# A change to a kernel

A Trainium2 kernel in raw Bass. Each change is traced through the code before it is run; then its result is given, and at the end why.

## The inputs

From the reference program:

~~~python
kernel_name = 'mk_hybrid_d1_jaxref_r8_6e7c26'
~~~

The reference program's inputs, by name, type and shape:

~~~text
L0_attn_a_x: float32 [32, 256, 128]
L0_attn_a_Wq: float32 [128, 128]
L0_attn_a_bq: float32 [128]
L0_attn_a_Wk: float32 [128, 128]
L0_attn_a_bk: float32 [128]
L0_attn_a_Wv: float32 [128, 128]
L0_attn_a_bv: float32 [128]
L0_attn_a_Wo: float32 [128, 128]
L0_attn_a_bo: float32 [128]
L0_attn_b_w_q: float32 [128, 128]
L0_attn_b_s_q: float32 []
L0_attn_b_b_q: float32 [128]
L0_attn_b_w_k: float32 [128, 128]
L0_attn_b_s_k: float32 []
L0_attn_b_b_k: float32 [128]
L0_attn_b_w_v: float32 [128, 128]
L0_attn_b_s_v: float32 []
L0_attn_b_b_v: float32 [128]
L0_attn_b_w_o: float32 [128, 128]
L0_attn_b_s_o: float32 []
L0_attn_b_b_o: float32 [128]
L0_ffn_W: float32 [128, 128]
L0_ffn_b: float32 [128]
L0_ffn_lora_down: float32 [4, 100]
L0_ffn_lora_up: float32 [50, 4]
L0_ffn_down_aux: float32 [100, 128]
L0_ffn_up_aux: float32 [128, 50]
~~~

## The kernel

This version passes the check below.

~~~python
import concourse.bass as bass
from concourse import mybir
from contextlib import ExitStack
TURNS, HALF = 64, 32
T, C, H, D = 256, 128, 16, 8
TT = T // 128
PARTS = 3
ROW0 = 28
KMAX = ROW0 + PARTS * PARTS * D
KALL = KMAX + 2
STACKS = 16 * (1 + PARTS)
PARTS_OUT = 16 * (1 + PARTS)
LN_EPS = 1e-5
FIRST, LAST = -6, TURNS + 3
SETUP_STEP = FIRST + 2
UNROLL = 4
SEGMENTS = [(FIRST, 12, False), (6, 16, True), (22, 15, False), (37, 20, True), (57, 11, False)]
assert SEGMENTS[-1][0] + SEGMENTS[-1][1] - 1 == LAST
PE_AT = {"x1T": 1, "xnT": 1, "q": 4, "mrow": 5, "k": 8, "z": 9, "y0": 12, "y1": 13, "v": 15}
ACT_AT = {"x1T": 1, "xnT": 2, "o_sb": 3, "mrow": 5, "xn_0": 12, "xn_1": 13, "v": 15}
DVE_AT = {"mxp1": 0, "st2_1": 1, "mxp2": 2, "aggr2": 3, "st1_0": 4, "st1_1": 5, "aggr1": 6, "x2_0": 10, "x2_1": 10,
          "recip": 12, "x1": 14, "st2_0": 15}
QK_OUT_AT = [{(0, 0): 4, (0, 1): 6, (0, 2): 7, (1, 0): 8, (1, 1): 9, (1, 2): 10},
             {(0, 0): 4, (0, 1): 6, (1, 0): 8, (1, 1): 10}]
QUADS_AT = {0: 6, 1: 10, 2: 14, 3: 18}
POOL_ORDER = ["x1b", "xb", "splits", "norm", "rstd", "rope"]
SP_ORDER = ["stacks", "sums", "parts", "rows", "reciprocals"]
ST_BANK = [0, 1, 2] * 5 + [1]
ST_BEFORE = [max(j for j in range(-H, h) if ST_BANK[j % H] == ST_BANK[h]) for h in range(H)]
class Step:
    def __init__(self, c, i=None):
        self.c, self.i = c, i
    def has(self, off):
        return 0 <= self.c + off < TURNS
    def second(self, off):
        return self.c + off >= HALF
    def ring(self, off, size):
        return (self.c + off) % size
    def lin(self, per, off, extra=0):
        base = per * (self.c + off) + extra
        return base if self.i is None else self.i * (UNROLL * per) + base
def reach(eng, sem, n, per, off, extra=0):
    if per * (n.c + off) + extra > 0:
        eng.wait_ge(sem, n.lin(per, off, extra))
def reach_all(eng, n, *targets):
    values = [(sem, n.lin(per, off, extra)) for sem, per, off, extra in targets if per * (n.c + off) + extra > 0]
    if n.i is not None:
        values = [(sem, eng.to_reg(value)) for sem, value in values]
    for sem, value in values:
        eng.wait_ge(sem, value)
def steps(eng, body):
    for first, count, looped in SEGMENTS:
        if looped:
            with eng.Fori(0, count // UNROLL) as i:
                for u in range(UNROLL):
                    body(Step(first + u, i))
        else:
            for c in range(first, first + count):
                body(Step(c))
PACKS = {
    "pack_first": [("ident", 128, 128), ("wqT0", 128, 128), ("wkT0", 128, 128), ("cols0", 128, 3), ("cols1", 128, 3),
                   ("lo_downT", 100, 4), ("aux_down", 100, 128), ("lo_upT", 4, 50), ("aux_upT", 50, 128),
                   ("wfT", 128, 128)],
    "pack_second": [("cos_t", 128, 512), ("sin_t", 128, 512), ("wqT1", 128, 128), ("wkT1", 128, 128)]
                   + [(f"{w}{a}{r}", 128, 128) for a in range(2)
                      for w, r in (("wvT", ""), ("woT", ""), ("woP", 0), ("woP", 1))],
    "pack_rows": [("bo0", 128, 128), ("bo1", 128, 128), ("bf", 128, 128), ("scal", 128, 4)],
}
def build(nc, io, out):
    F32, BF16 = mybir.dt.float32, mybir.dt.bfloat16
    ALU, ACT, AX = mybir.AluOpType, mybir.ActivationFunctionType, mybir.AxisListType.X
    ctx = ExitStack()
    with ctx:
        def sb(name, shape, dt=F32):
            return ctx.enter_context(nc.sbuf_tensor(name, shape, dt))
        def sem(name):
            return ctx.enter_context(nc.semaphore(name))
        mid = nc.dram_tensor("mid", [HALF, T, C], F32, kind="Internal").ap()
        q_dram = nc.dram_tensor("q_dram", [2, PARTS, D, H, T], BF16, kind="Internal").ap()
        k_dram = nc.dram_tensor("k_dram", [2, D, PARTS, H, T], BF16, kind="Internal").ap()
        rsum_dram = nc.dram_tensor("rsum_dram", [128, 32], F32, kind="Internal").ap()
        packed = {}
        for name, fields in PACKS.items():
            tile = sb(name, [128, sum(width for _, _, width in fields)])
            at = 0
            for field, rows, width in fields:
                packed[field] = tile[0:rows, at:at + width]
                at += width
            packed[name] = tile[:, :]
        ident, wfT = packed["ident"], packed["wfT"]
        cos_t, sin_t = (packed[f].rearrange("p (w t) -> p w t", w=2) for f in ("cos_t", "sin_t"))
        wqT, wkT, wvT, woT, cols, bo_rows = ([packed[f"{f}{a}"] for a in range(2)]
                                             for f in ("wqT", "wkT", "wvT", "woT", "cols", "bo"))
        woP = [[packed[f"woP{a}{r}"] for r in range(2)] for a in range(2)]
        bf_rows, scal = packed["bf"], packed["scal"]
        lo_downT, aux_down, lo_upT, aux_upT = (packed[f] for f in ("lo_downT", "aux_down", "lo_upT", "aux_upT"))
        bv_rep = sb("bv_rep", [128, 2, 128])
        lo1 = sb("lo1", [4, 128])
        lo2 = sb("lo2", [50, 128])
        half_neg = sb("half_neg", [128, 2 * TT])
        eps = sb("eps", [128, 2 * TT])
        minus_one = sb("minus_one", [128, TT])
        averages = sb("averages", [128, 128])
        xa = sb("xa", [128, 2, 2, TT, C])
        xr = sb("xr", [128, 2, 2, TT, C])
        x2 = sb("x2", [128, 2, 2, TT, C])
        xn = sb("xn", [128, TT, C])
        xnT = sb("xnT", [128, 4, T])
        qk_raw = sb("qk_raw", [128, 2, T])
        qk_swap = sb("qk_swap", [128, 2, T])
        qk_cos = sb("qk_cos", [128, 2, T])
        qk = sb("qk", [128, 2, 2, T])
        rest = sb("rest", [128, 2, T])
        part = sb("part", [128, 2, 2, PARTS, T], BF16)
        qs = sb("qs", [KALL, 4, H, T], BF16)
        ks = sb("ks", [KALL, 4, H, T], BF16)
        mx = sb("mx", [128, 2, TT, H])
        mxp = sb("mxp", [128, TT, 128], BF16)
        mrow = sb("mrow", [2 * H, 2, T], BF16)
        ident_bf = sb("ident_bf", [128, 128], BF16)
        vpad = sb("vpad", [128, 4, TT, 2, 8, 32])
        pt = sb("pt", [128, 4, 4, TT, T])
        o_sb = sb("o_sb", [128, 2, 2, T])
        rs = sb("rs", [128, 32])
        rinv = sb("rinv", [128, 32])
        rb = sb("rb", [128, 2, T])
        ctxn = sb("ctxn", [128, 2, T])
        xb = sb("xb", [128, TT, C])
        x1 = sb("x1", [128, TT, C])
        x1b = sb("x1b", [128, TT, C])
        x1T = sb("x1T", [128, T])
        stat = sb("stat", [128, 2 * TT, 6])
        mv = sb("mv", [128, 2 * TT, 2])
        ve = sb("ve", [128, 2 * TT])
        rstd = sb("rstd", [128, 2 * TT])
        nm1 = sb("nm1", [128, TT])
        mr1 = sb("mr1", [128, TT])
        ps_st = ctx.enter_context(nc.psum_tensor("ps_st", [128, 3, TT, T], F32))
        ps_mx = ctx.enter_context(nc.psum_tensor("ps_mx", [128, 2, TT, T], F32))
        ps_pv = ctx.enter_context(nc.psum_tensor("ps_pv", [128, 2, T], F32))
        ps_small = ctx.enter_context(nc.psum_tensor("ps_small", [128, 2, 512], F32))
        first_in, consts_in, fill_in = sem("first_in"), sem("consts_in"), sem("fill_in")
        setup_pe, setup_dve, setup_pool = sem("setup_pe"), sem("setup_dve"), sem("setup_pool")
        zeros_ok = sem("zeros_ok")
        xa_in = sem("xa_in")
        xr_in = sem("xr_in")
        x2_out = sem("x2_out")
        parts_out = sem("parts_out")
        stacks_in = sem("stacks_in")
        mrows_in = sem("mrows_in")
        rsum_in = sem("rsum_in")
        rinv_out = sem("rinv_out")
        rb_in = sem("rb_in")
        aggr1, aggr2 = sem("aggr1"), sem("aggr2")
        stats1, stats2, mr1_ok, xn_ok = sem("stats1"), sem("stats2"), sem("mr1_ok"), sem("xn_ok")
        ve_ok, nm1_ok, rstd_ok = sem("ve_ok"), sem("nm1_ok"), sem("rstd_ok")
        xnT_ps, xnT_ok = sem("xnT_ps"), sem("xnT_ok")
        q_ps, k_ps, q_ok, k_ok = sem("q_ps"), sem("k_ps"), sem("q_ok"), sem("k_ok")
        rope_a, rope_ok = sem("rope_a"), sem("rope_ok")
        rest_ok, parts_ok = sem("rest_ok"), sem("parts_ok")
        v_ps, v_ok = sem("v_ps"), sem("v_ok")
        mx_ps = sem("mx_ps")
        mx_ok = sem("mx_ok")
        mxp1_ok, mxp_ok, mrow_ps, mrow_ok = sem("mxp1_ok"), sem("mxp_ok"), sem("mrow_ps"), sem("mrow_ok")
        st_ps = sem("st_ps")
        exp_ok = sem("exp_ok")
        pv_ps = sem("pv_ps")
        o_ok, rinv_ok, norm_ok = sem("o_ok"), sem("rinv_ok"), sem("norm_ok")
        y_ps, xb_ok, x1_ok, x1b_ok = sem("y_ps"), sem("xb_ok"), sem("x1_ok"), sem("x1b_ok")
        x1T_ps, x1T_ok = sem("x1T_ps"), sem("x1T_ok")
        z_ps, x2_ok = sem("z_ps"), sem("x2_ok")
        SMALL = {"x1T": (-3, x1T_ok, 0), "mrow": (1, mrow_ok, 0), "k": (5, k_ok, 0), "y": (-2, x1_ok, 0),
                 "xnT": (5, xnT_ok, 1), "q": (5, q_ok, 1), "z": (-3, x2_ok, 1), "v": (2, v_ok, 1)}
        ORDER = [[name for name in SMALL if SMALL[name][2] == bank] for bank in range(2)]
        def small(name):
            return ps_small[:, SMALL[name][2]]
        def small_bank_free(eng, n, name):
            order = ORDER[SMALL[name][2]]
            for at in range(order.index(name) - 1, -3 * len(order), -1):
                off, reader, _ = SMALL[order[at % len(order)]]
                off += at // len(order)
                if n.has(off):
                    return reach(eng, reader, n, 1, off + 1)
        block = ctx.enter_context(nc.Block())
        SETUP_DVE = 6
        N_CONST = 16 * (len(PACKS) - 1)
        N_FIXED = 22
        def pair_of(tensor, n, off):
            view = tensor.rearrange("(g two) (i p) c -> p g two i c", two=2, p=128)
            base = (n.c + off) // 2 % (HALF // 2)
            if n.i is None:
                return view[:, base]
            return view[:, bass.ds(n.i * (UNROLL // 2) + base, 1)].rearrange("p g two i c -> p (g two) i c")
        @block.sync
        def _(sp):
            sp.dma_start(xa[:, 0], pair_of(io["x"], Step(FIRST), -FIRST)).then_inc(xa_in, 16)
            sp.dma_start(packed["pack_first"], io["pack_first"]).then_inc(first_in, 16)
            sp.dma_start(packed["pack_second"], io["pack_second"]).then_inc(consts_in, 16)
            sp.dma_start(packed["pack_rows"], io["pack_rows"].partition_broadcast(128)).then_inc(consts_in, 16)
            sp.dma_start(ks[KMAX:KALL], io["ones"].partition_broadcast(KALL - KMAX)
                         .unsqueeze(1).broadcast_to((KALL - KMAX, 4, H * T))).then_inc(fill_in, 16)
            def load_x(n, off, to, done):
                sp.dma_start(to[:, (n.c + off) // 2 % 2], pair_of(mid if n.second(off) else io["x"], n, off)
                             ).then_inc(done, 16)
            def step(n, job):
                if job == "parts" and n.has(4):
                    reach_all(sp, n, (parts_ok, 1, 5, 0), (stacks_in, STACKS, 3, 0))
                    sp.dma_start(q_dram[n.ring(4, 2)].rearrange("s d h t -> (d h) s t"), part[:, n.ring(4, 2), 0]
                                 ).then_inc(parts_out, 16)
                    for a in range(PARTS):
                        sp.dma_start(k_dram[n.ring(4, 2), :, a], part[:, n.ring(4, 2), 1, a]).then_inc(parts_out, 16)
                if job == "rows":
                    load_xa, load_xr = n.c % 2 and n.has(7), n.c % 2 == 0 and n.has(0)
                    waits = []
                    if n.has(1):
                        waits += [(mrows_in, 16, 1, 0), (mrow_ok, 1, 2, 0)]
                    if load_xa:
                        waits += [(xa_in, 8, 7, 0), (xn_ok, 1, 5, 0)]
                        if n.second(7):
                            waits += [(x2_out, 8, 9 - HALF, 0)]
                    if load_xr:
                        waits += [(xr_in, 8, 0, 0), (xb_ok, 1, -2, 0)]
                    reach_all(sp, n, *waits)
                    if n.has(1):
                        sp.dma_start(qs[KMAX:KALL, n.ring(1, 4)], mrow[:, n.ring(1, 2)]).then_inc(mrows_in, 16)
                    if load_xa:
                        load_x(n, 7, xa, xa_in)
                    if load_xr:
                        load_x(n, 0, xr, xr_in)
                if job == "sums":
                    store = n.c % 2 and n.has(-4)
                    waits = []
                    if n.has(-1):
                        waits += [(rsum_in, 32, -1, 0), (o_ok, 1, 0, 0), (rinv_ok, 1, -1, 0)]
                    if store:
                        waits += [(x2_out, 8, -5, 0), (x2_ok, 1, -3, 0)]
                    reach_all(sp, n, *waits)
                    if n.has(-1):
                        for i in range(2):
                            sp.dma_start(rs[64 * i:64 * i + 64, :], o_sb[16 + i:128:32, n.ring(-1, 2)]
                                         ).then_inc(rsum_in, 16)
                    if store:
                        sp.dma_start(pair_of(out if n.second(-4) else mid, n, -5), x2[:, (n.c - 5) // 2 % 2]
                                     ).then_inc(x2_out, 16)
                if job == "stacks" and n.has(3):
                    reach_all(sp, n,
                              (parts_out, PARTS_OUT, 4, 0),
                              (stacks_in, STACKS, 3, 0),
                              (st_ps, 16, 0, 0))
                    q_rows = q_dram[n.ring(3, 2)].rearrange("s d h t -> (s d) (h t)")
                    sp.dma_start(qs[ROW0:KMAX, n.ring(3, 4)],
                                 q_rows.unsqueeze(1).broadcast_to((PARTS * D, PARTS, H * T))).then_inc(stacks_in, 16)
                    k_rows = k_dram[n.ring(3, 2)].rearrange("d s h t -> (d s) (h t)")
                    for a in range(PARTS):
                        sp.dma_start(ks[ROW0 + a * PARTS * D:ROW0 + (a + 1) * PARTS * D, n.ring(3, 4)], k_rows
                                     ).then_inc(stacks_in, 16)
                if job == "reciprocals" and n.has(-1):
                    reach_all(sp, n, (rinv_ok, 1, 0, 0), (rb_in, 32, -1, 0))
                    sp.dma_start(rsum_dram, rinv[:, :]).then_inc(rinv_out, 16)
                    reach_all(sp, n, (rinv_out, 16, 0, 0), (norm_ok, 1, -1, 0))
                    back = rsum_dram.rearrange("(i j c) n -> i j (c n)", i=2, j=4)
                    for i in range(2):
                        sp.dma_start(rb[i:128:2], back[i].unsqueeze(1).broadcast_to((4, 16, 512))
                                     ).then_inc(rb_in, 16)
            def all_jobs(n):
                for job in SP_ORDER:
                    step(n, job)
            steps(sp, all_jobs)
            sp.wait_ge(x2_out, 8 * TURNS)
        @block.gpsimd
        def _(pool):
            fixed = [(half_neg[:, :], -0.5), (eps[:, :], LN_EPS), (minus_one[:, :], -1.0), (averages[:, :], 1.0 / C), (mxp[:, :, :], 0.0),
                     (vpad[:, :, :, :, :, :], 0.0)]
            fixed += [(vpad[:, ring, s, i, :, 16 + i:32:2], 1.0)
                      for i in range(2) for ring in range(4) for s in range(TT)]
            assert len(fixed) == N_FIXED
            for done, (place, value) in enumerate(fixed):
                nc.gpsimd.memset(place, value).then_inc(setup_pool, 1)
                pool.wait_ge(setup_pool, done + 1)
            def step(n, job):
                if job == "splits" and n.has(4):
                    now, to = qk[:, n.ring(4, 2)], part[:, n.ring(4, 2)]
                    if n.second(4):
                        reach(pool, k_ok, n, 1, 5)
                        reach(pool, parts_out, n, PARTS_OUT, 3)
                    else:
                        reach(pool, rope_ok, n, 1, 5)
                    reach(pool, parts_ok, n, 1, 4)
                    nc.gpsimd.tensor_tensor(to[:, :, 1], now, to[:, :, 0], ALU.subtract)
                    nc.gpsimd.tensor_tensor(rest[:, :, :], now, to[:, :, 0], ALU.subtract).then_inc(rest_ok, 1)
                    reach(pool, rest_ok, n, 1, 5)
                    nc.gpsimd.tensor_tensor(to[:, :, 2], rest[:, :, :], to[:, :, 1], ALU.subtract).then_inc(parts_ok, 1)
                if job == "rstd" and (n.has(6) or n.has(-3)):
                    low, high = (0 if n.has(-3) else TT), (2 * TT if n.has(6) else TT)
                    both = slice(low, high)
                    if n.has(-3):
                        reach(pool, aggr2, n, 1, -2)
                        reach(pool, x2_ok, n, 1, -3)
                    if n.has(6):
                        reach(pool, aggr1, n, 1, 7)
                        reach(pool, xn_ok, n, 1, 6)
                    nc.gpsimd.tensor_tensor(ve[:, both], mv[:, both, 1], eps[:, both], ALU.add).then_inc(ve_ok, 1)
                    reach(pool, ve_ok, n, 1, 7)
                    nc.gpsimd.tensor_tensor(rstd[:, both], ve[:, both], half_neg[:, both], ALU.pow).then_inc(rstd_ok, 1)
                    if n.has(6):
                        nc.gpsimd.tensor_tensor(nm1[:, :], mv[:, TT:2 * TT, 0], minus_one[:, :], ALU.mult
                                                ).then_inc(nm1_ok, 1)
                        reach(pool, rstd_ok, n, 1, 7)
                        reach(pool, nm1_ok, n, 1, 7)
                        nc.gpsimd.tensor_tensor(mr1[:, :], nm1[:, :], rstd[:, TT:2 * TT], ALU.mult).then_inc(mr1_ok, 1)
                if job == "norm" and n.has(-2):
                    reach(pool, rb_in, n, 32, -1)
                    reach(pool, y_ps, n, 1, -2)
                    nc.gpsimd.tensor_tensor(ctxn[:, :, :], o_sb[:, n.ring(-2, 2)], rb[:, :, :], ALU.mult
                                            ).then_inc(norm_ok, 1)
                if job == "xb" and n.has(-2):
                    if n.c % 2 == 0:
                        reach(pool, xr_in, n, 8, 0)
                    reach(pool, x1_ok, n, 1, -2)
                    bias = bo_rows[int(n.second(-2))].unsqueeze(1).broadcast_to((128, TT, C))
                    nc.gpsimd.tensor_tensor(xb[:, :, :], xr[:, (n.c - 2) // 2 % 2, n.c % 2], bias, ALU.add
                                            ).then_inc(xb_ok, 1)
                if job == "x1b" and n.has(-3):
                    reach(pool, x1_ok, n, 1, -2)
                    reach(pool, x2_ok, n, 1, -3)
                    nc.gpsimd.tensor_tensor(x1b[:, :, :], x1[:, :, :],
                                            bf_rows.unsqueeze(1).broadcast_to((128, TT, C)), ALU.add
                                            ).then_inc(x1b_ok, 1)
                if job == "rope" and n.has(5) and not n.second(5):
                    reach(pool, k_ok, n, 1, 6)
                    nc.gpsimd.tensor_tensor(qk_cos[:, :, :], qk_raw[:, :, :], cos_t, ALU.mult)
                    nc.gpsimd.tensor_tensor(qk_swap[:, :, :], qk_swap[:, :, :], sin_t, ALU.mult).then_inc(rope_a, 1)
                    reach(pool, rope_a, n, 1, 6)
                    nc.gpsimd.tensor_tensor(qk[:, n.ring(5, 2)], qk_cos[:, :, :], qk_swap[:, :, :], ALU.add)
                    reach(pool, parts_out, n, PARTS_OUT, 4)
                    nc.gpsimd.tensor_tensor(part[:, n.ring(5, 2), :, 0], qk_cos[:, :, :], qk_swap[:, :, :], ALU.add
                                            ).then_inc(rope_ok, 1)
            def all_jobs(n):
                if n.c == FIRST + 1:
                    pool.wait_ge(consts_in, N_CONST)
                if n.c == 0 and n.i is None:
                    pool.wait_ge(setup_dve, SETUP_DVE)
                for job in POOL_ORDER:
                    step(n, job)
            steps(pool, all_jobs)
        @block.scalar
        def _(act):
            act.wait_ge(first_in, 16)
            act.wait_ge(setup_pool, N_FIXED)
            def qk_out(n, w, lot):
                src = small("qk"[w])[:, 0:T]
                if n.second(5):
                    to = part[:, n.ring(5, 2), w, 0] if lot == 1 else qk[:, n.ring(5, 2), w]
                    return nc.scalar.activation(to, src, ACT.Identity, scale=scal[:, w:w + 1],
                                                bias=cols[1][:, w:w + 1])
                if lot == 0:
                    return nc.scalar.activation(qk_raw[:, w], src, ACT.Identity, bias=cols[0][:, w:w + 1])
                to, of = (slice(0, 64), slice(64, 128)) if lot == 1 else (slice(64, 128), slice(0, 64))
                return nc.scalar.activation(qk_swap[to, w], src[of], ACT.Identity, bias=cols[0][of, w:w + 1])
            def step(n):
                for h in range(H):
                    if n.has(0):
                        u = h // 4
                        act.wait_ge(st_ps, n.lin(16, 0, h + 1))
                        if h % 4 == 0:
                            reach(act, pv_ps, n, 4, -1, u + 1)
                        nc.scalar.activation(pt[:, u, h % 4], ps_st[:, ST_BANK[h]], ACT.Exp,
                                             scale=float(D) ** -0.5).then_inc(exp_ok, 1)
                    if h == ACT_AT["xnT"] and n.has(5):
                        reach(act, xnT_ps, n, 1, 6)
                        reach(act, v_ps, n, 1, 2)
                        nc.scalar.activation(xnT[:, n.ring(5, 4)], small("xnT")[:, 0:T], ACT.Copy
                                             ).then_inc(xnT_ok, 1)
                    if h == ACT_AT["mrow"] and n.has(1):
                        reach(act, mrow_ps, n, 1, 2)
                        reach(act, mrows_in, n, 16, 0)
                        nc.scalar.activation(mrow[:, n.ring(1, 2)], small("mrow")[0:2 * H, 0:T], ACT.Copy
                                             ).then_inc(mrow_ok, 1)
                    if h == ACT_AT["o_sb"] and n.has(-1):
                        reach(act, pv_ps, n, 4, 0)
                        reach(act, norm_ok, n, 1, -2)
                        nc.scalar.activation(o_sb[:, n.ring(-1, 2)], ps_pv[:, :, :], ACT.Copy).then_inc(o_ok, 1)
                    for (w, lot), at in QK_OUT_AT[n.second(5)].items():
                        if h != at or not n.has(5):
                            continue
                        if lot == 0:
                            reach(act, (q_ps, k_ps)[w], n, 1, 6)
                        if (w, lot) == (0, 0):
                            if n.second(5):
                                reach(act, parts_ok, n, 1, 4)
                            else:
                                reach(act, rope_ok, n, 1, 5)
                        if n.second(5) and (w, lot) == (0, 1):
                            reach(act, parts_out, n, PARTS_OUT, 4)
                        last = qk_out(n, w, lot)
                        if (w, lot + 1) not in QK_OUT_AT[n.second(5)]:
                            last.then_inc((q_ok, k_ok)[w], 1)
                    for i in range(TT):
                        if h == ACT_AT[f"xn_{i}"] and n.has(6):
                            if i == 0:
                                reach(act, mr1_ok, n, 1, 7)
                                reach(act, xnT_ps, n, 1, 6)
                            last = nc.scalar.activation(xn[:, i], xa[:, (n.c + 6) // 2 % 2, n.c % 2, i],
                                                        ACT.Identity, scale=rstd[:, TT + i:TT + i + 1], bias=mr1[:, i:i + 1])
                            if i == 1:
                                last.then_inc(xn_ok, 1)
                    if h == ACT_AT["x1T"] and n.has(-3):
                        reach(act, x1T_ps, n, 1, -2)
                        reach(act, z_ps, n, 1, -3)
                        nc.scalar.activation(x1T[:, :], small("x1T")[:, 0:T], ACT.Copy).then_inc(x1T_ok, 1)
                    if h == ACT_AT["v"] and n.has(2):
                        reach(act, v_ps, n, 1, 3)
                        reach(act, pv_ps, n, 4, -1)
                        scale = scal[:, 2:3] if n.second(2) else 1.0
                        src = small("v")[:, 0:TT * C].rearrange("p (s i h d) -> p s i h d", s=TT, i=2, h=8)
                        for i in range(2):
                            last = nc.scalar.activation(vpad[:, n.ring(2, 4), :, i, :, i:16:2], src[:, :, i],
                                                        ACT.Identity, scale=scale)
                        last.then_inc(v_ok, 1)
            steps(act, step)
        @block.vector
        def _(dve):
            def setup():
                dve.wait_ge(consts_in, N_CONST)
                dve.wait_ge(setup_pool, N_FIXED)
                dve.wait_ge(setup_pe, 1)
                nc.vector.tensor_copy(lo1[:, :], ps_pv[0:4, 0, 0:128]).then_inc(setup_dve, 1)
                nc.vector.tensor_copy(ident_bf[:, :], ident)
                for a in range(2):
                    nc.vector.tensor_copy(bv_rep[:, a], cols[a][:, 2:3].broadcast_to((128, 128)))
                dve.wait_ge(setup_pe, 2)
                nc.vector.tensor_copy(lo2[:, :], ps_pv[0:50, 0, 0:128]).then_inc(setup_dve, 1)
                dve.wait_ge(setup_pe, 3)
                nc.vector.tensor_tensor(wfT, ps_pv[:, 0, 0:128], wfT, ALU.add).then_inc(setup_dve, 1)
                dve.wait_ge(setup_pe, 4)
                nc.vector.tensor_tensor(bo_rows[0], ps_pv[:, 0, 0:128], bo_rows[0], ALU.add).then_inc(setup_dve, 1)
                nc.vector.scalar_tensor_tensor(bo_rows[1], ps_pv[:, 0, 128:256], scal[:, 3:4], bo_rows[1],
                                               ALU.mult, ALU.add).then_inc(setup_dve, 1)
                nc.vector.tensor_tensor(wfT, wfT, ps_pv[:, 1, 0:128], ALU.subtract).then_inc(setup_dve, 1)
                nc.vector.memset(qs[0:ROW0], 0.0).then_inc(zeros_ok, 1)
                nc.vector.memset(ks[0:ROW0], 0.0).then_inc(zeros_ok, 1)
            def statistics(x, row, done, tile):
                last = nc.vector.bn_stats(stat[:, row + tile, :], x[:, tile, :])
                if tile == TT - 1:
                    last.then_inc(done, 1)
            def variance(row, done):
                for i in range(TT):
                    last = nc.vector.bn_aggr(mv[:, row + i, :], stat[:, row + i, :])
                last.then_inc(done, 1)
            def tiles(bank):
                return bank[:, 0:TT * C].rearrange("p (i c) -> p i c", i=TT)
            def step(n):
                if n.c == SETUP_STEP:
                    setup()
                xa_now = xa[:, (n.c + 6) // 2 % 2, n.c % 2]
                for h in range(H):
                    if h == DVE_AT["aggr1"] and n.has(6):
                        reach(dve, stats1, n, 1, 7)
                        reach(dve, mr1_ok, n, 1, 6)
                    if h == DVE_AT["aggr2"] and n.has(-3):
                        reach(dve, stats2, n, 1, -2)
                        reach(dve, rstd_ok, n, 1, 6)
                    if h == DVE_AT["st1_0"] and n.has(6):
                        reach(dve, aggr1, n, 1, 6)
                    if h == DVE_AT["st2_0"] and n.has(-2):
                        reach(dve, aggr2, n, 1, -2)
                    if n.has(2):
                        if h == 0:
                            reach(dve, mxp_ok, n, 1, 1)
                        dve.wait_ge(mx_ps, n.lin(16, 2, h + 1))
                        nc.vector.tensor_reduce(mx[:, n.ring(2, 2), :, h], ps_mx[:, h % 2], AX, ALU.max,
                                                negate=True).then_inc(mx_ok, 1)
                    if h == DVE_AT["mxp1"] and n.has(1):
                        reach(dve, mx_ok, n, 16, 2)
                        reach(dve, mrow_ps, n, 1, 1)
                        nc.vector.tensor_copy(mxp[:, :, 0:H], mx[:, n.ring(1, 2)]).then_inc(mxp1_ok, 1)
                    if h == DVE_AT["mxp2"] and n.has(1):
                        reach(dve, mxp1_ok, n, 1, 2)
                        nc.vector.tensor_tensor(mxp[:, :, H:2 * H], mx[:, n.ring(1, 2)], mxp[:, :, 0:H], ALU.subtract
                                                ).then_inc(mxp_ok, 1)
                    if h == DVE_AT["aggr2"] and n.has(-3):
                        variance(0, aggr2)
                    for i in range(TT):
                        if h == DVE_AT[f"st1_{i}"] and n.has(6):
                            if i == 0 and n.c % 2 == 0:
                                reach(dve, xa_in, n, 8, 8)
                            statistics(xa_now, TT, stats1, i)
                    if h == DVE_AT["aggr1"] and n.has(6):
                        variance(TT, aggr1)
                    if h == DVE_AT["recip"] and n.has(-1):
                        reach(dve, rsum_in, n, 32, 0)
                        reach(dve, rinv_out, n, 16, -1)
                        nc.vector.reciprocal(rinv[:, :], rs[:, :]).then_inc(rinv_ok, 1)
                    if h == DVE_AT["x1"] and n.has(-2):
                        reach(dve, y_ps, n, 1, -1)
                        reach(dve, xb_ok, n, 1, -1)
                        reach(dve, x1b_ok, n, 1, -2)
                        reach(dve, x1T_ps, n, 1, -2)
                        y = tiles(small("y"))
                        if n.second(-2):
                            nc.vector.scalar_tensor_tensor(x1[:, :, :], y, scal[:, 3:4], xb[:, :, :],
                                                           ALU.mult, ALU.add).then_inc(x1_ok, 1)
                        else:
                            nc.vector.tensor_tensor(x1[:, :, :], y, xb[:, :, :], ALU.add).then_inc(x1_ok, 1)
                    if h == DVE_AT["st2_0"] and n.has(-2):
                        reach(dve, x1_ok, n, 1, -1)
                        statistics(x1, 0, stats2, 0)
                    if h == DVE_AT["st2_1"] and n.has(-3):
                        statistics(x1, 0, stats2, 1)
                    for i in range(TT):
                        if h == DVE_AT[f"x2_{i}"] and n.has(-3):
                            if i == 0:
                                reach(dve, rstd_ok, n, 1, 7)
                                reach(dve, x1b_ok, n, 1, -2)
                                reach(dve, z_ps, n, 1, -2)
                                if n.c % 2:
                                    reach(dve, x2_out, n, 8, -5)
                            last = nc.vector.scalar_tensor_tensor(
                                x2[:, (n.c - 3) // 2 % 2, (n.c - 3) % 2, i], tiles(small("z"))[:, i],
                                rstd[:, i:i + 1], x1b[:, i], ALU.mult, ALU.add)
                            if i == 1:
                                last.then_inc(x2_ok, 1)
            steps(dve, step)
        @block.tensor
        def _(pe):
            mm = nc.tensor.matmul
            pe.wait_ge(first_in, 16)
            def setup():
                pe.wait_ge(consts_in, N_CONST)
                mm(ps_pv[0:4, 0, 0:128], lo_downT, aux_down, start=True, stop=True).then_inc(setup_pe, 1)
                pe.wait_ge(setup_dve, 1)
                mm(ps_pv[0:50, 0, 0:128], lo_upT, lo1[:, :], start=True, stop=True).then_inc(setup_pe, 1)
                pe.wait_ge(setup_dve, 2)
                mm(ps_pv[:, 0, 0:128], lo2[:, :], aux_upT, start=True, stop=True).then_inc(setup_pe, 1)
                pe.wait_ge(setup_dve, 3)
                pe.wait_ge(setup_pool, N_FIXED)
                for a in range(2):
                    mm(ps_pv[:, 0, a * 128:a * 128 + 128], bv_rep[:, a], woT[a], start=True, stop=True)
                mm(ps_pv[:, 1, 0:128], averages[:, :], wfT, start=True, stop=True).then_inc(setup_pe, 1)
                pe.wait_ge(setup_dve, SETUP_DVE)
                pe.wait_ge(fill_in, 16)
            def key_major_scores(n, h):
                if h == 0:
                    reach(pe, mrows_in, n, 16, 1)
                reach(pe, exp_ok, n, 16, 0, ST_BEFORE[h] + 1)
                r = n.ring(0, 4)
                for s in range(TT):
                    last = mm(ps_st[:, ST_BANK[h], s], ks[0:KALL, r, h, s * 128:s * 128 + 128],
                              qs[0:KALL, r, h, :], start=True, stop=True)
                last.then_inc(st_ps, 1)
            def token_major_scores(n, h):
                if h == 0 and n.c == -2:
                    pe.wait_ge(zeros_ok, 2)
                if h == 0:
                    reach(pe, stacks_in, n, STACKS, 3)
                r = n.ring(2, 4)
                reach(pe, mx_ok, n, 16, 2, h - 1)
                for i in range(TT):
                    last = mm(ps_mx[:, h % 2, i], qs[0:KMAX, r, h, i * 128:i * 128 + 128],
                              ks[0:KMAX, r, h, :], start=True, stop=True)
                last.then_inc(mx_ps, 1)
            def times_v(n, off, u):
                i, r = u % 2, u // 2
                reach(pe, exp_ok, n, 16, off, 4 * u + 4)
                if u == 0:
                    reach(pe, v_ok, n, 1, off + 1)
                    reach(pe, o_ok, n, 1, off)
                for s in range(TT):
                    for j in range(4):
                        last = mm(ps_pv[32 * j:32 * j + 32, r], vpad[:, n.ring(off, 4), s, i, r * 4 + j, :],
                                  pt[:, u, j, s], start=(i == 0 and s == 0), stop=(i == 1 and s == 1))
                last.then_inc(pv_ps, 1)
            def small_product(n, name, pieces):
                off = SMALL[name][0]
                if not n.has(off):
                    return
                bank, a = small(name), int(n.second(off))
                if 0 in pieces:
                    small_bank_free(pe, n, name)
                if name == "xnT":
                    if 0 in pieces:
                        reach(pe, xn_ok, n, 1, 6)
                    for i in pieces:
                        last = nc.tensor.transpose(bank[:, i * 128:i * 128 + 128], xn[:, i], ident)
                    done = xnT_ps
                if name == "mrow":
                    if 0 in pieces:
                        reach(pe, mxp_ok, n, 1, 2)
                    for i in pieces:
                        last = mm(bank[:, i * 128:i * 128 + 128], mxp[:, i], ident_bf[:, :], start=True, stop=True)
                    done = mrow_ps
                if name == "q":
                    reach(pe, xnT_ok, n, 1, 6)
                    last = mm(bank[:, 0:T], wqT[a], xnT[:, n.ring(5, 4)], start=True, stop=True)
                    done = q_ps
                if name == "k":
                    last = mm(bank[:, 0:T], wkT[a], xnT[:, n.ring(5, 4)], start=True, stop=True)
                    done = k_ps
                if name == "x1T":
                    if 0 in pieces:
                        reach(pe, x1_ok, n, 1, -2)
                    for i in pieces:
                        last = nc.tensor.transpose(bank[:, i * 128:i * 128 + 128], x1[:, i], ident)
                    done = x1T_ps
                if name == "y":
                    if 0 in pieces:
                        reach(pe, norm_ok, n, 1, -1)
                    for i in pieces:
                        for r in range(2):
                            last = mm(bank[:, i * C:i * C + C], ctxn[:, r, i * 128:i * 128 + 128], woP[a][r],
                                      start=(r == 0), stop=(r == 1))
                    done = y_ps
                if name == "v":
                    for i in pieces:
                        last = mm(bank[:, i * C:i * C + C], xnT[:, n.ring(2, 4), i * 128:i * 128 + 128], wvT[a],
                                  start=True, stop=True)
                    done = v_ps
                if name == "z":
                    if 0 in pieces:
                        reach(pe, x1T_ok, n, 1, -2)
                    for i in pieces:
                        last = mm(bank[:, i * C:i * C + C], x1T[:, i * 128:i * 128 + 128], wfT,
                                  start=True, stop=True)
                    done = z_ps
                if 1 in pieces:
                    last.then_inc(done, 1)
            small_at = [("y", (0,), PE_AT["y0"]), ("y", (1,), PE_AT["y1"])]
            small_at += [(name, (0, 1), PE_AT[name]) for name in ("q", "k", "z", "xnT", "mrow", "x1T", "v")]
            def step(n):
                if n.c == SETUP_STEP:
                    setup()
                for h in range(H):
                    if n.has(0):
                        key_major_scores(n, h)
                    for name, pieces, at in small_at:
                        if h == at:
                            small_product(n, name, pieces)
                    if n.has(2):
                        token_major_scores(n, h)
                    for u, at in QUADS_AT.items():
                        if h == at % H and n.has(-(at // H)):
                            times_v(n, -(at // H), u)
            steps(pe, step)
def kernel(**inputs):
    import numpy as np
    import concourse.bacc as bacc
    from concourse.bass_utils import run_bass_kernel_spmd
    g = {k: np.asarray(v) for k, v in inputs.items()}
    a, b, f = "L0_attn_a_", "L0_attn_b_", "L0_ffn_"
    names = [(a + "Wq", a + "Wk", a + "Wv", a + "Wo", a + "bq", a + "bk", a + "bv", a + "bo"),
             (b + "w_q", b + "w_k", b + "w_v", b + "w_o", b + "b_q", b + "b_k", b + "b_v", b + "b_o")]
    qk_order = np.array([8 * h + d for d in range(8) for h in range(16)])
    head = lambda i, r, j: 4 * (2 * r + i) + j
    v_order = np.array([8 * head(i, r, j) + d for i in range(2) for r in range(2) for j in range(4) for d in range(8)])
    inv_freq = (1.0 / 10000.0 ** (np.arange(0, 8, 2, dtype=np.float32) / 8)).astype(np.float32)
    angle = np.arange(256, dtype=np.float32)[None, :] * inv_freq[:, None]
    cos_t = np.repeat(np.cos(angle), 16, axis=0)
    sin_t = np.repeat(np.sin(angle), 16, axis=0)
    cos_t = np.concatenate([cos_t, cos_t]).astype(np.float32)
    sin_t = np.concatenate([-sin_t, sin_t]).astype(np.float32)
    fields = {
        "ident": np.eye(128, dtype=np.float32),
        "cos_t": np.concatenate([cos_t, cos_t], axis=1), "sin_t": np.concatenate([sin_t, sin_t], axis=1),
        "wfT": g[f + "W"].T, "lo_downT": g[f + "lora_down"].T, "aux_down": g[f + "down_aux"],
        "lo_upT": g[f + "lora_up"].T, "aux_upT": g[f + "up_aux"].T, "bf": g[f + "b"],
        "scal": np.stack([g[b + "s_q"], g[b + "s_k"], g[b + "s_v"], g[b + "s_o"]]).reshape(4),
    }
    for n, (wq, wk, wv, wo, bq, bk, bv, bo) in enumerate(names):
        fields[f"wqT{n}"] = g[wq][qk_order].T
        fields[f"wkT{n}"] = g[wk][qk_order].T
        fields[f"wvT{n}"] = g[wv][v_order].T
        fields[f"woT{n}"] = g[wo].T
        fields[f"cols{n}"] = np.stack([g[bq][qk_order], g[bk][qk_order], g[bv]], axis=1)
        fields[f"bo{n}"] = g[bo]
        for r in range(2):
            padded = np.zeros((128, 128), np.float32)
            for i in range(2):
                for j in range(4):
                    padded[32 * j + i:32 * j + 16:2] = g[wo].T[8 * head(i, r, j):8 * head(i, r, j) + 8]
            fields[f"woP{n}{r}"] = padded
    arrays = {"x": g[a + "x"],
              "ones": np.ones(H * T).astype(mybir.dt.np(mybir.dt.bfloat16))}
    for name, pack in PACKS.items():
        if name == "pack_rows":
            arrays[name] = np.concatenate([fields[field] for field, _, _ in pack])
            continue
        tile = np.zeros((128, sum(width for _, _, width in pack)), np.float32)
        at = 0
        for field, rows, width in pack:
            tile[0:rows, at:at + width] = fields[field]
            at += width
        arrays[name] = tile
    arrays = {f"in_{k}": np.ascontiguousarray(v) for k, v in arrays.items()}
    nc = bacc.Bacc("TRN2", target_bir_lowering=False, num_devices=1)
    io = {k[3:]: nc.dram_tensor(k, v.shape, mybir.dt.from_np(v.dtype), kind="ExternalInput").ap()
          for k, v in arrays.items()}
    out = nc.dram_tensor("out", (32, 256, 128), mybir.dt.float32, kind="ExternalOutput").ap()
    build(nc, io, out)
    r = run_bass_kernel_spmd(nc, [arrays], core_ids=[0])
    return r.results[0]["out"]
~~~

## The check

Each version is built for the chip and then run in the instruction-level simulator with its race detector on. The run must end, and the outputs must be finite and agree with the reference within bounds. A version can fail by a data race, a semaphore race, a deadlock, NaN or inf, wrong values, a read of memory that it has not written, or a refusal by the build. The simulator fills memory that was never written with NaN and refuses most reads of bytes that still belong to an earlier tile.

## Change 1, to the kernel above

~~~diff
--- before.py
+++ after.py
@@ -11,6 +11,7 @@
 STACKS = 16 * (1 + PARTS)
 PARTS_OUT = 16 * (1 + PARTS)
 LN_EPS = 1e-5
+COPIES = 2
 FIRST, LAST = -6, TURNS + 3
 SETUP_STEP = FIRST + 2
 UNROLL = 4
@@ -18,12 +19,13 @@
 assert SEGMENTS[-1][0] + SEGMENTS[-1][1] - 1 == LAST
 PE_AT = {"x1T": 1, "xnT": 1, "q": 4, "mrow": 5, "k": 8, "z": 9, "y0": 12, "y1": 13, "v": 15}
 ACT_AT = {"x1T": 1, "xnT": 2, "o_sb": 3, "mrow": 5, "xn_0": 12, "xn_1": 13, "v": 15}
-DVE_AT = {"mxp1": 0, "st2_1": 1, "mxp2": 2, "aggr2": 3, "st1_0": 4, "st1_1": 5, "aggr1": 6, "x2_0": 10, "x2_1": 10,
+DVE_AT = {"st2_1": 1, "aggr2": 3, "st1_0": 4, "st1_1": 5, "aggr1": 6, "x2_0": 10, "x2_1": 10,
           "recip": 12, "x1": 14, "st2_0": 15}
 QK_OUT_AT = [{(0, 0): 4, (0, 1): 6, (0, 2): 7, (1, 0): 8, (1, 1): 9, (1, 2): 10},
              {(0, 0): 4, (0, 1): 6, (1, 0): 8, (1, 1): 10}]
 QUADS_AT = {0: 6, 1: 10, 2: 14, 3: 18}
-POOL_ORDER = ["x1b", "xb", "splits", "norm", "rstd", "rope"]
+POOL_ORDER = ["x1b", "xb", "mxp", "splits", "norm", "rstd", "rope"]
+POOL_LAST = ["x1b", "xb", "rstd", "norm"]
 SP_ORDER = ["stacks", "sums", "parts", "rows", "reciprocals"]
 ST_BANK = [0, 1, 2] * 5 + [1]
 ST_BEFORE = [max(j for j in range(-H, h) if ST_BANK[j % H] == ST_BANK[h]) for h in range(H)]
@@ -78,7 +80,7 @@
         mid = nc.dram_tensor("mid", [HALF, T, C], F32, kind="Internal").ap()
         q_dram = nc.dram_tensor("q_dram", [2, PARTS, D, H, T], BF16, kind="Internal").ap()
         k_dram = nc.dram_tensor("k_dram", [2, D, PARTS, H, T], BF16, kind="Internal").ap()
-        rsum_dram = nc.dram_tensor("rsum_dram", [128, 32], F32, kind="Internal").ap()
+        rsum_dram = nc.dram_tensor("rsum_dram", [8, COPIES, 16, 32], F32, kind="Internal").ap()
         packed = {}
         for name, fields in PACKS.items():
             tile = sb(name, [128, sum(width for _, _, width in fields)])
@@ -101,6 +103,7 @@
         eps = sb("eps", [128, 2 * TT])
         minus_one = sb("minus_one", [128, TT])
         averages = sb("averages", [128, 128])
+        warm = sb("warm", [128, 1])
         xa = sb("xa", [128, 2, 2, TT, C])
         xr = sb("xr", [128, 2, 2, TT, C])
         x2 = sb("x2", [128, 2, 2, TT, C])
@@ -141,7 +144,7 @@
         ps_small = ctx.enter_context(nc.psum_tensor("ps_small", [128, 2, 512], F32))
         first_in, consts_in, fill_in = sem("first_in"), sem("consts_in"), sem("fill_in")
         setup_pe, setup_dve, setup_pool = sem("setup_pe"), sem("setup_dve"), sem("setup_pool")
-        zeros_ok = sem("zeros_ok")
+        vpad_in = sem("vpad_in")
         xa_in = sem("xa_in")
         xr_in = sem("xr_in")
         x2_out = sem("x2_out")
@@ -184,7 +187,7 @@
         block = ctx.enter_context(nc.Block())
         SETUP_DVE = 6
         N_CONST = 16 * (len(PACKS) - 1)
-        N_FIXED = 22
+        N_FIXED = 5
         def pair_of(tensor, n, off):
             view = tensor.rearrange("(g two) (i p) c -> p g two i c", two=2, p=128)
             base = (n.c + off) // 2 % (HALF // 2)
@@ -199,6 +202,12 @@
             sp.dma_start(packed["pack_rows"], io["pack_rows"].partition_broadcast(128)).then_inc(consts_in, 16)
             sp.dma_start(ks[KMAX:KALL], io["ones"].partition_broadcast(KALL - KMAX)
                          .unsqueeze(1).broadcast_to((KALL - KMAX, 4, H * T))).then_inc(fill_in, 16)
+            def fill():
+                for stack in (qs, ks):
+                    sp.dma_start(stack[0:ROW0], io["zeros"].partition_broadcast(ROW0)
+                                 .unsqueeze(1).broadcast_to((ROW0, 4, H * T))).then_inc(fill_in, 16)
+                sp.dma_start(vpad.rearrange("p q s i h d -> p q (s i h d)"), io["vpad"].partition_broadcast(128)
+                             .unsqueeze(1).broadcast_to((128, 4, TT * 2 * 8 * 32))).then_inc(vpad_in, 16)
             def load_x(n, off, to, done):
                 sp.dma_start(to[:, (n.c + off) // 2 % 2], pair_of(mid if n.second(off) else io["x"], n, off)
                              ).then_inc(done, 16)
@@ -256,23 +265,24 @@
                                      ).then_inc(stacks_in, 16)
                 if job == "reciprocals" and n.has(-1):
                     reach_all(sp, n, (rinv_ok, 1, 0, 0), (rb_in, 32, -1, 0))
-                    sp.dma_start(rsum_dram, rinv[:, :]).then_inc(rinv_out, 16)
-                    reach_all(sp, n, (rinv_out, 16, 0, 0), (norm_ok, 1, -1, 0))
-                    back = rsum_dram.rearrange("(i j c) n -> i j (c n)", i=2, j=4)
+                    for e in range(COPIES):
+                        sp.dma_start(rsum_dram[:, e], rinv[:, :]).then_inc(rinv_out, 16)
+                    reach_all(sp, n, (rinv_out, 16 * COPIES, 0, 0), (norm_ok, 1, -1, 0))
+                    back = rsum_dram.rearrange("(i j) e c n -> i (j e) (c n)", i=2)
                     for i in range(2):
-                        sp.dma_start(rb[i:128:2], back[i].unsqueeze(1).broadcast_to((4, 16, 512))
+                        sp.dma_start(rb[i:128:2], back[i].unsqueeze(1).broadcast_to((4 * COPIES, 16 // COPIES, 512))
                                      ).then_inc(rb_in, 16)
             def all_jobs(n):
                 for job in SP_ORDER:
                     step(n, job)
+                if n.c == FIRST + 1:
+                    fill()
             steps(sp, all_jobs)
             sp.wait_ge(x2_out, 8 * TURNS)
         @block.gpsimd
         def _(pool):
-            fixed = [(half_neg[:, :], -0.5), (eps[:, :], LN_EPS), (minus_one[:, :], -1.0), (averages[:, :], 1.0 / C), (mxp[:, :, :], 0.0),
-                     (vpad[:, :, :, :, :, :], 0.0)]
-            fixed += [(vpad[:, ring, s, i, :, 16 + i:32:2], 1.0)
-                      for i in range(2) for ring in range(4) for s in range(TT)]
+            fixed = [(half_neg[:, :], -0.5), (eps[:, :], LN_EPS), (minus_one[:, :], -1.0), (averages[:, :], 1.0 / C),
+                     (mxp[:, :, :], 0.0)]
             assert len(fixed) == N_FIXED
             for done, (place, value) in enumerate(fixed):
                 nc.gpsimd.memset(place, value).then_inc(setup_pool, 1)
@@ -320,6 +330,13 @@
                     bias = bo_rows[int(n.second(-2))].unsqueeze(1).broadcast_to((128, TT, C))
                     nc.gpsimd.tensor_tensor(xb[:, :, :], xr[:, (n.c - 2) // 2 % 2, n.c % 2], bias, ALU.add
                                             ).then_inc(xb_ok, 1)
+                if job == "mxp" and n.has(1):
+                    reach(pool, mx_ok, n, 16, 2)
+                    reach(pool, mrow_ps, n, 1, 1)
+                    nc.gpsimd.tensor_copy(mxp[:, :, 0:H], mx[:, n.ring(1, 2)]).then_inc(mxp1_ok, 1)
+                    reach(pool, mxp1_ok, n, 1, 2)
+                    nc.gpsimd.tensor_tensor(mxp[:, :, H:2 * H], mx[:, n.ring(1, 2)], mxp[:, :, 0:H], ALU.subtract
+                                            ).then_inc(mxp_ok, 1)
                 if job == "x1b" and n.has(-3):
                     reach(pool, x1_ok, n, 1, -2)
                     reach(pool, x2_ok, n, 1, -3)
@@ -340,13 +357,14 @@
                     pool.wait_ge(consts_in, N_CONST)
                 if n.c == 0 and n.i is None:
                     pool.wait_ge(setup_dve, SETUP_DVE)
-                for job in POOL_ORDER:
+                for job in POOL_ORDER if n.has(1) else POOL_LAST:
                     step(n, job)
             steps(pool, all_jobs)
         @block.scalar
         def _(act):
+            act.wait_ge(setup_pool, 1)
+            nc.scalar.activation(warm[:, :], half_neg[:, 0:1], ACT.Exp)
             act.wait_ge(first_in, 16)
-            act.wait_ge(setup_pool, N_FIXED)
             def qk_out(n, w, lot):
                 src = small("qk"[w])[:, 0:T]
                 if n.second(5):
@@ -409,6 +427,8 @@
                         reach(act, z_ps, n, 1, -3)
                         nc.scalar.activation(x1T[:, :], small("x1T")[:, 0:T], ACT.Copy).then_inc(x1T_ok, 1)
                     if h == ACT_AT["v"] and n.has(2):
+                        if n.c == -2:
+                            act.wait_ge(vpad_in, 16)
                         reach(act, v_ps, n, 1, 3)
                         reach(act, pv_ps, n, 4, -1)
                         scale = scal[:, 2:3] if n.second(2) else 1.0
@@ -437,8 +457,6 @@
                 nc.vector.scalar_tensor_tensor(bo_rows[1], ps_pv[:, 0, 128:256], scal[:, 3:4], bo_rows[1],
                                                ALU.mult, ALU.add).then_inc(setup_dve, 1)
                 nc.vector.tensor_tensor(wfT, wfT, ps_pv[:, 1, 0:128], ALU.subtract).then_inc(setup_dve, 1)
-                nc.vector.memset(qs[0:ROW0], 0.0).then_inc(zeros_ok, 1)
-                nc.vector.memset(ks[0:ROW0], 0.0).then_inc(zeros_ok, 1)
             def statistics(x, row, done, tile):
                 last = nc.vector.bn_stats(stat[:, row + tile, :], x[:, tile, :])
                 if tile == TT - 1:
@@ -470,14 +488,6 @@
                         dve.wait_ge(mx_ps, n.lin(16, 2, h + 1))
                         nc.vector.tensor_reduce(mx[:, n.ring(2, 2), :, h], ps_mx[:, h % 2], AX, ALU.max,
                                                 negate=True).then_inc(mx_ok, 1)
-                    if h == DVE_AT["mxp1"] and n.has(1):
-                        reach(dve, mx_ok, n, 16, 2)
-                        reach(dve, mrow_ps, n, 1, 1)
-                        nc.vector.tensor_copy(mxp[:, :, 0:H], mx[:, n.ring(1, 2)]).then_inc(mxp1_ok, 1)
-                    if h == DVE_AT["mxp2"] and n.has(1):
-                        reach(dve, mxp1_ok, n, 1, 2)
-                        nc.vector.tensor_tensor(mxp[:, :, H:2 * H], mx[:, n.ring(1, 2)], mxp[:, :, 0:H], ALU.subtract
-                                                ).then_inc(mxp_ok, 1)
                     if h == DVE_AT["aggr2"] and n.has(-3):
                         variance(0, aggr2)
                     for i in range(TT):
@@ -489,7 +499,7 @@
                         variance(TT, aggr1)
                     if h == DVE_AT["recip"] and n.has(-1):
                         reach(dve, rsum_in, n, 32, 0)
-                        reach(dve, rinv_out, n, 16, -1)
+                        reach(dve, rinv_out, n, 16 * COPIES, -1)
                         nc.vector.reciprocal(rinv[:, :], rs[:, :]).then_inc(rinv_ok, 1)
                     if h == DVE_AT["x1"] and n.has(-2):
                         reach(dve, y_ps, n, 1, -1)
@@ -538,7 +548,6 @@
                     mm(ps_pv[:, 0, a * 128:a * 128 + 128], bv_rep[:, a], woT[a], start=True, stop=True)
                 mm(ps_pv[:, 1, 0:128], averages[:, :], wfT, start=True, stop=True).then_inc(setup_pe, 1)
                 pe.wait_ge(setup_dve, SETUP_DVE)
-                pe.wait_ge(fill_in, 16)
             def key_major_scores(n, h):
                 if h == 0:
                     reach(pe, mrows_in, n, 16, 1)
@@ -550,7 +559,7 @@
                 last.then_inc(st_ps, 1)
             def token_major_scores(n, h):
                 if h == 0 and n.c == -2:
-                    pe.wait_ge(zeros_ok, 2)
+                    pe.wait_ge(fill_in, 48)
                 if h == 0:
                     reach(pe, stacks_in, n, STACKS, 3)
                 r = n.ring(2, 4)
@@ -679,7 +688,12 @@
                     padded[32 * j + i:32 * j + 16:2] = g[wo].T[8 * head(i, r, j):8 * head(i, r, j) + 8]
             fields[f"woP{n}{r}"] = padded
     arrays = {"x": g[a + "x"],
-              "ones": np.ones(H * T).astype(mybir.dt.np(mybir.dt.bfloat16))}
+              "ones": np.ones(H * T).astype(mybir.dt.np(mybir.dt.bfloat16)),
+              "zeros": np.zeros(H * T).astype(mybir.dt.np(mybir.dt.bfloat16))}
+    arrays["vpad"] = np.zeros((TT, 2, 8, 32), np.float32)
+    for i in range(2):
+        arrays["vpad"][:, i, :, 16 + i::2] = 1.0
+    arrays["vpad"] = arrays["vpad"].reshape(-1)
     for name, pack in PACKS.items():
         if name == "pack_rows":
             arrays[name] = np.concatenate([fields[field] for field, _, _ in pack])
~~~

### Trace

1. The hunks in order.
- Constants: `COPIES = 2`; the two `mxp` entries leave `DVE_AT`; `POOL_ORDER` gains `"mxp"`; `POOL_LAST = ["x1b", "xb", "rstd", "norm"]` is new.
- `rsum_dram` becomes `[8, COPIES, 16, 32]`; `warm` [128, 1] is added; `zeros_ok` is replaced by `vpad_in`; `N_FIXED` goes from 22 to 5.
- SP: `fill()` at `FIRST + 1` writes `qs[0:28]`, `ks[0:28]` (`fill_in`) and `vpad` (`vpad_in`). The `reciprocals` job writes two copies and reads them back with other shapes.
- Pool: the vpad memsets are gone, the `mxp` job is new, and the job list is `POOL_ORDER if n.has(1) else POOL_LAST`.
- ScalarE: a warm Exp after `setup_pool` 1, no wait on `N_FIXED`, and a `vpad_in` wait at c = -2.
- VectorE: the qs/ks memsets and both mxp operations are gone; the `rinv_out` wait is scaled by `COPIES`.
- PE: the `fill_in` 16 wait leaves setup; `fill_in` 48 replaces `zeros_ok` at c = -2.
- Host: arrays `zeros` (4096 bf16) and `vpad` (1024 fp32).

2. Reciprocal copies. `rsum_dram[:, e]` is [8, 16, 32], 4096 elements, against `rinv` [128, 32], also 4096. Are unequal shapes of equal count accepted? The kept line that copies `o_sb[16 + i:128:32, ...]` ([4, 2, 256]) into `rs[64 * i:64 * i + 64, :]` ([64, 32]) has the same mismatch in a kernel that builds. On the return, `"(i j) e c n -> i (j e) (c n)"` has strides of 1024 for j and 512 for e, so they merge to 8 entries of step 512. The broadcast is (8, 8, 512), or 64 rows of 512, matching `rb[i:128:2]`. Row k takes entry k // 8, hence j = k // 16, as before. The values agree.

3. Counts of `rinv_out`: 32 per turn. At c = 0, `has(-1)` is false. At c = 1, SP issues two DMAs and waits for 32 * 1. At c = 30 it waits for 960 after 30 turns. The wait is for the full sum, so both DMAs have landed. VectorE at c waits for 32 * (c - 1) before rewriting `rinv`. The earlier reads of `rsum_dram` are covered by `(rb_in, 32, -1, 0)`. This closes.

4. Fill. `fill_in` receives 16 (ones) + 16 (qs) + 16 (ks) = 48, and `pe.wait_ge(fill_in, 48)` stands before the first score matmul at c = -2. `key_major_scores` begins at c = 0 on the same engine, so dropping the setup wait exposes nothing. Rows 0:28 do not overlap the stacks at 28:100. The `vpad` destination is 1024 contiguous elements per ring, 4 rings, and the source is 1024 elements repeated 4 times. The host layout (s, i, h, d) puts 1.0 at d = 16+i, 18+i, ..., as the removed memsets did. ScalarE writes columns `i:16:2` only after `vpad_in` 16, and PE reads `vpad` after `v_ok`. This closes.

5. Warm activation. It reads `half_neg[:, 0:1]` after `setup_pool` 1, which is the first memset, in order, with a wait after each. Nothing reads `warm`. ScalarE's other reads of Pool data are `rstd` and `mr1`, guarded by `mr1_ok`. The dropped `N_FIXED` wait leaves no unguarded read; `averages` is still guarded in PE setup.

6. The moved mxp job. At step c Pool waits for `mx_ok` 16 * (c + 2), the end of VectorE's step c - 1, which wrote `mx[:, (c+1) % 2]`. At step c + 1 VectorE's first reduction rewrites that ring after `reach(dve, mxp_ok, n, 1, 1)`, value c + 2, which Pool posts at step c. The second Pool operation waits for `mxp1_ok` c + 2, and the rewrite of `mxp` waits for `mrow_ps` c + 1. All operands are SBUF, as GpSimd requires. For c = -1 the values are 16, 0, 1 and 1. The job itself is ordered.

7. The job selection. `n.has(1)` is `0 <= c + 1 < 64`, true for c = -1 to 62. At the far end c = 63..67 uses `POOL_LAST`; `splits`, `rope` and `mxp` have no work there (`has(4)`, `has(5)` and `has(1)` are false), so the late side loses nothing. Does the near side lose anything? For c = -6..-2 `has(1)` is also false, so `POOL_LAST` is used there too, and it holds no `splits` and no `rope`.
- c = -5: `rope` would treat turn 0 (`n.has(5) and not n.second(5)`). It is not called.
- c = -4, -3, -2: `rope` for turns 1, 2, 3 and `splits` for turns 0, 1, 2 are not called.
Hence neither `rope_ok` nor `parts_ok` is incremented at those steps. The only other route to `qk` and `part` is the ScalarE `second` branch, which starts at turn 32 and does not post `rope_ok`.

8. Who meets this first? At c = -6 `rstd` is in `POOL_LAST`, `mr1_ok` reaches 1, and ScalarE posts `xn_ok` 1. At c = -5 PE makes xnT, q and k for turn 0. ScalarE's q output there has `reach(act, rope_ok, n, 1, 5)` with value 0, so no wait, and it finishes the k lots and posts `k_ok` 1. At c = -4, h = 4, (w, lot) = (0, 0), the same line waits for `rope_ok` 1. Pool's only producer is the skipped call at c = -5, so ScalarE stops.

9. Could Pool get past and post it later? At c = -3 `rstd` does `reach(pool, xn_ok, n, 1, 6)`, value 3. Turn 2's xn is ScalarE work at c = -4, h = 12 and 13, behind the blocked h = 4. Pool therefore stops at c = -3. Even if it reached c = -1, `splits` for turn 3 precedes `rope` in `POOL_ORDER` and waits for `rope_ok` 4, with 0 posted. No schedule satisfies the wait.

10. Anything earlier? Up to c = -4 the live work is constants, xa loads, statistics, xn, xnT, q, k and the weight setup, plus the fills of step 4. The fills touch buffers not read before c = -2. `warm` adds only 4 bytes per partition. No unwritten read or unordered access appears before the stop. `qk_raw` is not read, since rope never runs.

11. The forecast is a certain hang: ScalarE at c = -4 waits for `rope_ok` 1, and Pool, having run `POOL_LAST` in the lead-in steps, never posts it. The copies, fills and mxp move all close, so this is the first and only fault found.

Verdict before the run: it deadlocks (chance of passing: 2 in 100).

### Result

The version deadlocked.

~~~text
DeadlockException: Deadlock detected!
simulate(): machine quiescent with 18 timeline(s) still parked — deadlock:
  core 0 I-1536: parked on SemWait { wait: SyncWait { sync_type: semaphore, id: 121, ant_name: Some("xn_ok"), wait_mode: sem_ge_imm, wait_value: Some(3), wait_reg: None }, receive_overhead_ns: 35 }
  core 0 I-2910: parked on SemWait { wait: SyncWait { sync_type: semaphore, id: 132, ant_name: Some("rope_ok"), wait_mode: sem_ge_imm, wait_value: Some(1), wait_reg: None }, receive_overhead_ns: 8 }
  core 0 I-5661: parked on SemWait { wait: SyncWait { sync_type: semaphore, id: 137, ant_name: Some("mx_ps"), wait_mode: sem_ge_imm, wait_value: Some(1), wait_reg: None }, receive_overhead_ns: 7 }
[cut]
~~~

## Trying a fix

Step 7 found the fault: `n.has(1)` is also false for c = -6 to -2. The printed `rope_ok` wait for 1 is step 8's stop, and `xn_ok` 3 is step 9's. `mx_ps` 1 is VectorE's first wait at c = -2. The short list must serve only the tail.

~~~diff
--- before.py
+++ after.py
@@ -358,5 +358,5 @@
                 if n.c == 0 and n.i is None:
                     pool.wait_ge(setup_dve, SETUP_DVE)
-                for job in POOL_ORDER if n.has(1) else POOL_LAST:
+                for job in POOL_LAST if n.c + 1 >= TURNS else POOL_ORDER:
                     step(n, job)
             steps(pool, all_jobs)
~~~

From c = -6 to 62 Pool now runs `POOL_ORDER`, so `rope` starts at c = -5 and `splits` at c = -4. The tail, c = 63 to 67, keeps `POOL_LAST`; its `rstd` waits for `aggr2`, which needs no norm of that step. The risk is what the hang hid: the moved mxp job, the use of the filled buffers and the two reciprocal copies had not run to the end. Their counts and orders close on recount, so a pass is likely. Chance of passing: 92 in 100.

The patched version passed the check.

The run confirms that full lists from c = -6 to 62 end the hang, with the whole change in one pass on the simulator (not on a chip). The patch cures the fault and adds no wait; each job's own `has` guard still rules. It gives up only the short order in the lead-in, where that order was the fault. No run isolated `COPIES`, the fills or the mxp move. The code shows no second place to mend.

## Why change 1 failed

A wait whose only increment is never issued cannot end. The rule follows from the code: which jobs enter Pool's program is fixed when the kernel is built. Before the change Pool ran one list at all steps, and each job's own `has` test decided whether it had a live turn, so `rope` and `splits` started on time.

A chip would hang too, since the missing instructions are absent from the program; the Trainium skill's page on debugging hangs lists unsatisfiable semaphore waits among the causes (not run).

The trace in hindsight. Step 7 decided it by evaluating `n.has(1)` at the near end as well as the far end, and the result bears out steps 8 and 9. The first run did not test the values and orders of steps 2, 3 and 6, because it stopped before any score or reciprocal was made, nor the use of the filled buffers in step 4. The patched version keeps the reciprocal copies, the fills and the moved `mxp` job unchanged and runs clean in the simulator, which agrees with those steps.

To carry over. When a pipelined kernel chooses a job list by a turn-range test, evaluate the test in the lead-in steps as well as the tail. Check that every job left out there has no live turn under its own offset, and that no wait needs its increment.
